# A change to a kernel

A Trainium2 kernel in raw Bass. Each change is traced through the code before it is run; then its result is given, and at the end why.

## The inputs

From the reference program:

~~~python
kernel_name = 'mk_flamingo_gated_d2_seqx_r4_fb84e5'
~~~

The reference program's inputs, by name, type and shape:

~~~text
x: float32 [16, 100, 512]
ctx_512: float32 [16, 361, 128]
g_xattn: float32 [2]
g_ffn: float32 [2]
L0_xattn_Wq: float32 [2048, 512]
L0_xattn_w_kc_q: float32 [16, 128, 384]
L0_xattn_w_kc_kv: float32 [16, 128, 128]
L0_xattn_W_qr: float32 [16, 384, 64]
L0_xattn_W_kr: float32 [16, 128, 64]
L0_xattn_Wo: float32 [512, 2048]
L0_ffn_w_gate: float32 [2048, 512]
L0_ffn_w_up: float32 [2048, 512]
L0_ffn_w_down: float32 [512, 2048]
L1_xattn_Wq: float32 [512, 512]
L1_xattn_Wkv_expand: float32 [1024, 128]
L1_xattn_Wout: float32 [512, 512]
L1_ffn_Wr: float32 [512, 7]
L1_ffn_br: float32 [7]
L1_ffn_gate_bias: float32 [7]
L1_ffn_Wup: float32 [7, 512, 512]
L1_ffn_bup: float32 [7, 512]
L1_ffn_Wgate: float32 [7, 512, 512]
L1_ffn_bgate: float32 [7, 512]
L1_ffn_Wdown: float32 [7, 512, 512]
L1_ffn_bdown: float32 [7, 512]
L1_ffn_Wsu: float32 [512, 512]
L1_ffn_bsu: float32 [512]
L1_ffn_Wsg: float32 [512, 512]
L1_ffn_bsg: float32 [512]
L1_ffn_Wsd: float32 [512, 512]
L1_ffn_bsd: float32 [512]
~~~

## The kernel

This version passes the check below. Parts that the changes do not touch are left out, as marked.

~~~python
from contextlib import ExitStack
import concourse.bass as bass
from concourse import mybir
from concourse.alu_op_type import AluOpType as ALU
F32 = mybir.dt.float32
F32R = mybir.dt.float32r
BF16 = mybir.dt.bfloat16
I32 = mybir.dt.int32
ACT = mybir.ActivationFunctionType
AX = mybir.AxisListType
B, S, D = 16, 100, 512
L, DC = 361, 128
LE = L + L % 2
KC = D // 128
EPS = 1e-5
H0, DK, CQ, R = 16, 128, 384, 64
PAIRS = H0 // 2
CB = CQ // 128
LC, LCN = 121, 3
HB = B // 2
HT = HB * S
NT = 400
GB = NT // S
# ... lines 24 to 29 left out
class Core:
    def __init__(self, nc, ctx):
        self.nc, self.ctx, self.stage_sems = nc, ctx, []
        self.x_all = self.sbuf("residual", [128, B, D])
# ... lines 34 to 36 left out
        self.eps = self.sbuf("eps", [128, 1])
        self.gates = self.sbuf("tanh_gates", [128, 4])
        self.mv_all = self.sbuf("mean_var", [128, B, 2])
        self.rstd_all = self.sbuf("rstd", [128, B])
        self.nmr_all = self.sbuf("minus_mean_rstd", [128, B])
        self.stats_all = self.sbuf("bn_stats", [128, B, 6])
        self.std_all = self.sbuf("std", [128, B])
        self.mv, self.rstd, self.nmr, self.stats, self.std = (
            a[0:S] for a in (self.mv_all, self.rstd_all, self.nmr_all, self.stats_all, self.std_all))
        self.wscale, self.winv = self.sbuf("ffn_w_scale", [128, 3]), self.sbuf("ffn_w_inverse", [128, 3])
        self.packed = (range(0, HT // 128), range(HT // 128, PT))
        self.tile_out = [nc.alloc_semaphore(f"x_tile_stored{t}") for t in range(PT)]
# ... lines 49 to 52 left out
    def load_rows(self, sp, x_next, b):
        sp.wait_ge(self.tile_out[min(b, PT - 1)], 16)
        sp.dma_start(self.x[:, b, :], x_next[b * S:(b + 1) * S, :]).then_inc(self.rows_in[b // GB], 16)
    def spin(self, pe, bank, count):
        for _ in range(count):
            pe.matmul(self.ps[:, bank, 0:128], self.ident[:], self.ident[:], start=True, stop=True)
    def sem(self, name):
        s = self.nc.alloc_semaphore(name)
        self.stage_sems.append(s)
        return s
# ... lines 63 to 66 left out
class NormSems:
    def __init__(self, core, tag):
        self.bn = core.sem(tag + "_bn")
        self.var = core.sem(tag + "_var")
        self.std = core.sem(tag + "_std")
        self.rstd = core.sem(tag + "_rstd")
def norm_stats_dve(dve, core, s, tiles):
    for t in tiles:
        dve.bn_stats(core.stats[:, t, :], core.x[:, t, :]).then_inc(s.bn, 1)
    for k, t in enumerate(tiles):
        dve.wait_ge(s.bn, k + 1)
        dve.bn_aggr(core.mv[:, t, :], core.stats[:, t, :]).then_inc(s.var, 1)
    norm_rstd_dve(dve, core, s.std, s.rstd, tiles)
def norm_rstd_dve(dve, core, std, rstd, tiles, earlier=0, all_rows=False):
    lo, hi = tiles.start, tiles.stop
    dve.wait_ge(std, earlier + 1)
    rows = slice(0, 128 if all_rows else S)
    mean, v, y = core.mv_all[rows, lo:hi, 0], core.mv_all[rows, lo:hi, 1], core.rstd_all[rows, lo:hi]
    tmp, m = core.std_all[rows, lo:hi], core.nmr_all[rows, lo:hi]
    steps = [
        lambda: dve.reciprocal(y, tmp),
        lambda: dve.tensor_tensor(tmp, y, y, ALU.mult),
        lambda: dve.scalar_tensor_tensor(out=tmp, in0=v, scalar=EPS, in1=tmp, op0=ALU.add, op1=ALU.mult),
        lambda: dve.tensor_scalar(tmp, tmp, -0.5, 1.5, ALU.mult, ALU.add),
        lambda: dve.tensor_tensor(y, y, tmp, ALU.mult),
        lambda: dve.scalar_tensor_tensor(out=m, in0=mean, scalar=-1.0, in1=y,
                                         op0=ALU.mult, op1=ALU.mult),
    ]
# ... lines 95 to 100 stand in the diff
                   ACT.Sqrt, bias=core.eps[0:S, 0:1]).then_inc(s.std, 1)
def latent_attention(core, x_in, x_rows, ctx_in, g_x, g_f, w_pack, rope_q, rope_k, w_ffn, w_quant):
    nc, ps = core.nc, core.ps
    tag = "la_"
    RUNS = 2 * PAIRS
    with ExitStack() as own:
        def sb(name, shape, dt=F32):
            return core.sbuf(tag + name, shape, dt, own)
        def sem(name):
            return core.sem(tag + name)
# ... lines 111 to 136 left out
        FIRST_SUM, EACH_SUM, FIRST_SIGN, EACH_SIGN = 1, 6, PAIRS + 1, 5
        raw_all = wts[1][:, 0:HB * LCN * DC].rearrange("p (b c d) -> p b c d", b=HB, c=LCN)
        CUTS = (3 * 128, 3 * 128 - HT % 128)
        RUN = 2 * CB * NT
        XN_AT = 4 * (HT - CUTS[1])
# ... lines 142 to 145 left out
        xn = [flat[0:S, i * RUN + XN_AT:i * RUN + XN_AT + D] for i in range(2)]
# ... lines 147 to 153 stand in the diff
        w_first, w_in = sem("first_weights_in"), [sem(f"weights_in{i}") for i in range(2)]
# ... lines 155 to 179 left out
        TILES0 = HT // 128
# ... lines 181 to 194 left out
        def chunks_of(n, again):
            first, each = (FIRST_SIGN, EACH_SIGN) if again else (FIRST_SUM, EACH_SUM)
# ... lines 197 to 209 left out
        def outs_at(n):
            lo = 13 if ends_half(n) else 15
# ... lines 212 to 219 left out
        def ctx_of(n, run, low):
            lo, hi = tokens_of(n, run)
            each = 2 * (hi - lo)
            return ctx_all[:, run, low * each:(low + 1) * each].rearrange("p (h s) -> p h s", h=2)
        def pieces(n, b):
            for run in range(2):
                lo, hi = (max(a, c) for a, c in zip(tokens_of(n, run), (b * S, 0)))
                hi = min(hi, (b + 1) * S)
# ... lines 228 to 233 left out
        def delta(n, run, k):
            lo, hi = (v + n // PAIRS * HT for v in tokens_of(n, run))
# ... lines 236 to 266 left out
        with nc.Block() as block:
            @block.sync
            def _(sp):
                sp.dma_start(core.x_all[:, 0:GB, :], x_in[:, 0:GB, :]).then_inc(x_loaded[0], 16)
                sp.dma_start(wts[0][:, 0:W_R], w_pack[0, :, 0:W_R]).then_inc(w_first, 16)
                sp.dma_start(core.x_all[:, GB:HB, :], x_in[:, GB:HB, :]).then_inc(x_loaded[1], 16)
# ... lines 273 to 278 left out
                def load_chunk(c):
                    m, lo, width = chunks[c]
# ... lines 281 to 293 left out
                def refill_signs(n, which):
                    for c in chunks_of(n, True)[which]:
                        m, lo, width = chunks[c]
# ... lines 297 to 332 left out
            def _(pool):
# ... lines 334 to 657 left out
            def _(act):
                def norm(t):
                    if t % HB >= 2:
                        act.wait_ge(x_t, t - 1)
                    act.activation(xn[t % 2], core.x[:, t, :], ACT.Identity, bias=core.nmr[:, t:t + 1],
                                   scale=core.rstd[:, t:t + 1]).then_inc(normed, 1)
# ... lines 664 to 688 left out
                def std(part):
                    ts = slice(PARTS[part].start, PARTS[part].stop)
                    act.wait_ge(x_var, PARTS[part].stop)
                    act.activation(core.std[:, ts], core.mv[:, ts, 1], ACT.Sqrt,
                                   bias=core.eps[0:S, 0:1]).then_inc(x_std, 1)
                def chunk(n, k):
                    for again in (False, True):
# ... lines 696 to 698 left out
                        m, lo, width = chunks[c]
# ... lines 700 to 707 left out
                def pair(n):
# ... lines 709 to 735 left out
                    for s in slots(n):
                        if s < ITEMS:
# ... lines 738 to 740 left out
                            act.activation(prob[:, s % 4, 0:L], ps[0:S, s % 2, 0:L], ACT.Exp,
                                           bias=nmax[:, s % 4:s % 4 + 1],
# ... lines 743 to 808 left out
            def _(dve):
                def stats(t):
# ... lines 811 to 828 left out
                def rope(n, u, c):
# ... lines 830 to 835 left out
                    if starts_half(n) and k == 0:
                        dve.wait_ge(x_t, n // PAIRS * HB + HB)
# ... lines 838 to 896 left out
                def pair(n):
# ... lines 898 to 915 left out
                    if n == RUNS - 1:
                        for t in core.packed[0]:
                            dve.wait_ge(x_bn, B + t + 1)
                            dve.bn_aggr(core.mv_all[:, t, :], core.stats_all[:, t, :]).then_inc(x_var, 1)
# ... lines 920 to 935 left out
                    qk_low(n, 0, 1)
# ... lines 937 to 943 stand in the diff
                                              negate=True).then_inc(s_max, 1)
# ... lines 945 to 969 left out
                        if s == TILE_AT + 2 and tile_of(n) is not None:
                            t = tile_of(n)
                            dve.wait_ge(f_add, t + 1)
                            dve.bn_stats(core.stats_all[:, t, :], core.x_all[:, t, :]).then_inc(x_bn, 1)
# ... lines 974 to 1024 left out
PT = -(-B * S // 128)
FIRST = 4
def rows_of_tile(t):
    return min(128, B * S - t * 128)
def quantised_ffn(core, w_quant, x_next, shared, w_att, ctx_in):
# ... lines 1030 to 1032 left out
    with ExitStack() as own:
        def sb(name, shape, dt=F32):
            return core.sbuf(tag + name, shape, dt, own)
        def sem(name):
            return core.sem(tag + name)
# ... lines 1038 to 1041 left out
        xmax, xscale, xinv = sb("x_max", [128, PT]), sb("x_scale", [128, PT]), sb("x_inverse", [128, PT])
        gscale, uscale = sb("gate_scale", [128, PT]), sb("up_scale", [128, PT])
# ... lines 1044 to 1047 left out
        XB = 3
        xn, xq = sb("xn", [128, XB, D]), sb("xn_quant", [128, 2, D], BF16)
        h = sb("hidden", [128, 2, DI])
        hq = sb("hidden_quant", [128, 2, DI], BF16)
# ... lines 1052 to 1059 stand in the diff
        g_psum, u_psum, g_out, u_out = sem("gate_psum"), sem("up_psum"), sem("gate_out"), sem("up_out")
        h_part = sem("h_part_absmax")
# ... lines 1062 to 1066 left out
        def psx(t):
            n = rows_of_tile(t)
# ... lines 1069 to 1073 left out
        with nc.Block() as block:
            @block.sync
            def _(sp):
# ... lines 1077 to 1080 left out
                for t in range(PT):
                    sp.wait_ge(o_add, t + 1)
                    n = rows_of_tile(t)
                    sp.dma_start(x_next[t * 128:t * 128 + n, :], core.x_all[0:n, t, :]).then_inc(core.tile_out[t], 16)
# ... lines 1085 to 1087 left out
            def _(pool):
                pool.memset(rnd[:], ROUND).then_inc(consts, 1)
# ... lines 1090 to 1096 stand in the diff
                                       core.nmr_all[0:n, t:t + 1], ALU.mult, ALU.add).then_inc(n_done, 1)
                for t in range(FIRST):
                    norm(t)
                for t in range(FIRST, PT):
                    n = rows_of_tile(t)
                    norm(t)
                    pool.wait_ge(n_inv, t + 1)
                    pool.tensor_scalar(xn[0:n, t % XB, :], xn[0:n, t % XB, :], xinv[0:n, t:t + 1], ROUND,
# ... lines 1105 to 1107 left out
            def _(pe):
                def turn_x(t):
# ... lines 1110 to 1119 left out
                    mm.then_inc(x_t, 1)
# ... lines 1121 to 1146 left out
                def narrow(t):
                    n = rows_of_tile(t)
# ... lines 1149 to 1152 left out
                    pe.wait_ge(x_done, min(PT, t + FIRST))
                    pe.wait_ge(t_out, t * 2 + 2)
                    for i in range(IC):
# ... lines 1156 to 1162 stand in the diff
                for t in range(PT):
                    widen(t, range(NC - 1))
                    if t:
                        turn(t - 1)
                        if t + FIRST - 1 < PT:
# ... lines 1168 to 1171 left out
                turn(PT - 1)
# ... lines 1173 to 1183 stand in the diff
                def widen(t, c):
                    n = rows_of_tile(t)
# ... lines 1186 to 1190 left out
                def turn(t):
                    n = rows_of_tile(t)
# ... lines 1193 to 1197 left out
                def scaled(t):
                    n, par = rows_of_tile(t), t % 2
# ... lines 1200 to 1207 stand in the diff
                    act.wait_ge(n_inv, t + 1)
                    act.activation(xn[0:n, t % XB, :], xn[0:n, t % XB, :], ACT.Identity, bias=rnd[0:n, 0:1],
# ... lines 1210 to 1216 stand in the diff
                    for c in range(NC - 1):
                        widen(t, c)
                    if t:
                        turn(t - 1)
                        if t + FIRST - 1 < PT:
# ... lines 1222 to 1224 left out
                turn(PT - 1)
            @block.vector
            def _(dve):
# ... lines 1228 to 1242 left out
                def x_quantise(t):
                    n = rows_of_tile(t)
                    dve.wait_ge(n_mul, t + 1)
                    if t >= 2:
                        dve.wait_ge(x_t, t - 1)
# ... lines 1248 to 1279 left out
                def add(t):
                    n = rows_of_tile(t)
                    dve.wait_ge(o_psum, t + 1)
                    x = core.x_all[0:n, t, :]
                    dve.scalar_tensor_tensor(out=x, in0=ps[0:n, 6 + t % 2, :], scalar=oscale[0:n, t % 2:t % 2 + 1],
                                             in1=x, op0=ALU.mult, op1=ALU.add).then_inc(o_add, 1)
                def batch_stats(g, half):
                    dve.wait_ge(core.rows_in[g], 16 * GB)
                    for b in range(2):
# ... lines 1289 to 1295 stand in the diff
                    x_scales(t)
# ... lines 1297 to 1311 stand in the diff
                        widen(t, c)
# ... lines 1313 to 1318 stand in the diff
                                    batch_stats(g, steps.index(t - 1))
                    h_scales(t)
                    if t + FIRST < PT:
# ... lines 1322 to 1327 stand in the diff
    return wa
# ... lines 1329 to 1357 left out
def causal_attention(core, wa, x_next):
    nc, ps = core.nc, core.ps
    tag = "ca_"
    with ExitStack() as own:
        def sb(name, shape, dt=F32):
            return core.sbuf(tag + name, shape, dt, own)
        def sem(name):
            return core.sem(tag + name)
        w, lat = wa.all, wa.lat[0:S]
        xn = sb("xn", [S, 2, D])
# ... lines 1368 to 1376 left out
        maskb, identb = sb("mask_bf16", [S, 2, S], BF16), sb("identity_bf16", [S, S], BF16)
# ... lines 1378 to 1384 stand in the diff
        v_psum, v_out = sem("v_psum"), sem("v_out")
# ... lines 1386 to 1389 left out
        o_psum, o_add, n_bn, late_bn = sem("out_psum"), sem("out_added"), sem("new_bn"), sem("late_bn")
        LATE, LATE_AT = B - GB, 4
        ITEMS = B * KC
# ... lines 1393 to 1398 stand in the diff
                 ("q", 1), ("k", 3), ("q", 2), ("v", 0), ("q", 3), ("v", 1), ("v", 2), ("v", 3)]
        NF = len(FRONT)
        def front_bank(k):
            return 6 + k % 2
        def score_banks(j):
            return slice(j % 2 * 2, j % 2 * 2 + 2)
# ... lines 1405 to 1412 left out
        def front_at(s):
            return (s // NF + 1, s % NF) if s < NF * (GROUPS - 1) else None
        with nc.Block() as block:
            @block.sync
            def _(sp):
                for b in (LATE + 1, LATE + 2, LATE, LATE + 3):
# ... lines 1419 to 1424 stand in the diff
                                   pattern=[[-1, S]], channel_multiplier=1).then_inc(mask_zero, 1)
                pool.memset(even[:], 0.0).then_inc(parity, 1)
                pool.wait_ge(parity, 1)
                for h in range(HPB):
                    pool.memset(even[h * HD:(h + 1) * HD, h % 2:h % 2 + 1], 1.0).then_inc(consts, 1)
                    pool.wait_ge(consts, 1 + h)
                pool.wait_ge(mask_zero, 2)
# ... lines 1432 to 1451 stand in the diff
                    if piece and FRONT[piece[1]][0] == "x":
                        t = piece[0] * GB + FRONT[piece[1]][1] + 2
                        if t < min(B, (piece[0] + 1) * GB + 2):
                            norm(t)
# ... lines 1456 to 1458 left out
            def _(pe):
                def front(g, k, n):
                    kind, i = FRONT[k]
                    bank = front_bank(n)
                    if n >= 2:
                        kind2, i2 = FRONT[(n - 2) % NF]
                        pe.wait_ge(*reader(kind2, (n - 2) // NF, i2))
                    if kind == "x":
                        t = g * GB + i
                        pe.wait_ge(normed, t + 1)
                        for c in range(KC):
                            mm = pe.transpose(ps[:, bank, c * S:(c + 1) * S], xn[:, t % 2, c * 128:(c + 1) * 128],
                                              core.ident[0:S, 0:S])
                        mm.then_inc(x_t, 1)
                    elif kind == "k":
                        pe.wait_ge(l_out, g + 1)
                        pe.matmul(ps[:, bank, 0:NT], w[:, A_K + i * 128:A_K + (i + 1) * 128],
                                  latt[:, g * GB:(g + 1) * GB, :].rearrange("p b s -> p (b s)"),
                                  start=True, stop=True).then_inc(k_psum, 1)
                    elif kind == "q":
                        pe.wait_ge(x_low, (g + 1) * GB)
                        for c in range(KC):
                            for j, (a, x) in enumerate(((wa.qh, xth), (wa.qh, xtl), (wa.ql, xth))):
                                mm = pe.matmul(ps[:, bank, 0:NT], a[:, c, i * 128:(i + 1) * 128], x[:, c, :],
                                               start=(c == 0 and j == 0), stop=(c == KC - 1 and j == 2))
                        mm.then_inc(q_psum, 1)
                    else:
                        pe.matmul(ps[0:S, bank, :], latt[:, g * GB + i, :], w[:, A_V:A_ALL],
                                  start=True, stop=True).then_inc(v_psum, 1)
# ... lines 1488 to 1523 left out
                def out(b):
                    pe.wait_ge(m_low, b + 1)
                    for c in range(KC):
                        for k, (a, m) in enumerate(((oh, wa.oh), (oh, wa.ol), (ol, wa.oh))):
# ... lines 1528 to 1530 left out
                for g in range(GROUPS):
# ... lines 1532 to 1538 stand in the diff
                pe.wait_ge(l_out, GROUPS)
                for s in range(SLOTS):
# ... lines 1541 to 1547 left out
                    if piece:
                        front(piece[0], piece[1], NF + s)
# ... lines 1550 to 1552 left out
            def _(act):
                def front(g, k, n):
                    kind, i = FRONT[k]
                    bank = front_bank(n)
                    if kind == "x":
                        t = g * GB + i
                        act.wait_ge(x_t, t + 1)
                        if g:
                            act.wait_ge(q_psum, g * KC)
                        act.copy(xth[:, :, i * S:(i + 1) * S],
                                 ps[:, bank, 0:KC * S].rearrange("p (c s) -> p c s", c=KC)).then_inc(x_high, 1)
                    elif kind == "k":
                        act.wait_ge(k_psum, g * KC + i + 1)
                        if g >= 2:
                            act.wait_ge(s_psum, (g - 1) * GB * KC)
                        for h in range(2):
                            act.activation(kt[:, g % 2, i, :, h, :],
                                           ps[:, bank, 0:NT].rearrange("p (b s) -> p b s", b=GB), ACT.Copy,
                                           scale=even[:, h:h + 1]).then_inc(k_out, 1)
                    elif kind == "q":
                        act.wait_ge(q_psum, g * KC + i + 1)
                        if g >= 2:
                            act.wait_ge(s_psum, (g - 1) * GB * KC)
                        act.activation(qt[:, g % 2, i, :], ps[:, bank, 0:NT], ACT.Copy,
                                       scale=float(HD) ** -0.5).then_inc(q_out, 1)
                    else:
                        b = g * GB + i
                        act.wait_ge(v_psum, b + 1)
                        if b >= VR:
                            act.wait_ge(m_psum, b - VR + 1)
                        act.copy(v[:, b % VR, :], ps[0:S, bank, :]).then_inc(v_out, 1)
# ... lines 1584 to 1592 left out
                def high(b):
                    act.wait_ge(m_psum, b + 1)
                    if b >= 2:
# ... lines 1596 to 1606 stand in the diff
                    act.copy(latt[:, g * GB:(g + 1) * GB, :].rearrange("p b s -> p (b s)"),
                             ps[:, g, 0:NT]).then_inc(l_out, 1)
                for k in range(NF):
                    front(0, k, k)
                for s in range(SLOTS):
                    piece = front_at(s - 1) if s else None
                    if piece:
                        front(piece[0], piece[1], NF + s - 1)
                    if 0 <= s - TURN_AT < ITEMS:
# ... lines 1616 to 1623 stand in the diff
            def _(dve):
                def front(g, k, n):
                    kind, i = FRONT[k]
                    bank = front_bank(n)
                    if kind == "x":
                        dve.wait_ge(x_high, g * GB + i + 1)
                        dve.tensor_tensor(xtl[:, :, i * S:(i + 1) * S],
                                          ps[:, bank, 0:KC * S].rearrange("p (c s) -> p c s", c=KC),
                                          xth[:, :, i * S:(i + 1) * S].bitcast(F32), ALU.subtract).then_inc(x_low, 1)
# ... lines 1633 to 1661 left out
                def stats(t):
# ... lines 1663 to 1680 stand in the diff
                        stats(LATE + s - LATE_AT)
                    if s == LATE_AT + GB:
                        dve.wait_ge(late_bn, 2 * GB)
# ... lines 1684 to 1690 stand in the diff
                    if piece:
                        front(piece[0], piece[1], NF + s - 1)
# ... lines 1693 to 1696 left out
                    if s >= STATS_AT and (s - STATS_AT) % KC == 0:
# ... lines 1698 to 1703 stand in the diff
UP, GATE, DOWN = range(MATS)
BT = 128
BN = 2 * BT
N_TOK = B * S
ROWS = N_TOK + BT
# ... lines 1709 to 1711 left out
NP = (RT - E) // 2
NS = RT - 2 * NP
RB = NP + NS
# ... lines 1715 to 1717 left out
OWN = 6
XR = OWN + 2 * KC
# ... lines 1720 to 1747 left out
    return next(j for j in range(SH, BLOCKS) if is_pair(j) and version_of(j) == v)
# ... lines 1749 to 1752 left out
def expert_ffn(core, w_exp, b_exp, b_down, w_router, b_router, order, tokens, out):
    nc, ps = core.nc, core.ps
    tag = "ex_"
    rows = nc.dram_tensor("normed_rows", (ROWS, D), F32).ap()
    table = nc.dram_tensor("slot_table", (BT * RT, 2), I32).ap()
    with ExitStack() as own:
        def sb(name, shape, dt=F32):
            return core.sbuf(tag + name, shape, dt, own)
        def sem(name):
            return core.sem(tag + name)
        raw = sb("raw_weights", [128, MATS, KC * D])
        wh, wl = sb("weights_high", [128, MATS, KC * D], F32R), sb("weights_low", [128, MATS, KC * D], F32R)
        xn_own = sb("xn", [S, OWN, D])
# ... lines 1766 to 1780 left out
        bias, bsel = sb("biases", [128, EA, 2 * KC]), sb("block_biases", [128, RB + 1, 2 * KC])
# ... lines 1782 to 1789 left out
        one, two, hit = sb("first", [S, B, E]), sb("second", [S, B, E]), sb("hit", [S, B, E])
        both, earlier = sb("chosen", [S, B, E]), sb("earlier_in_tile", [S, B, E])
        top = sb("top", [S, B])
        before, ones = sb("before", [S, S]), sb("ones", [S, 128])
        count, upto = sb("count", [128, E, B]), sb("count_upto", [128, E, B])
        restart = sb("restart", [128, E, B])
        tiles, pairs, odd = sb("tiles", [128, E]), sb("pairs", [128, E]), sb("odd_tile", [128, E])
# ... lines 1797 to 1806 left out
        ns = NormSems(core, tag)
# ... lines 1808 to 1811 left out
        small_in, consts, tri_one = sem("small_in"), sem("consts"), sem("before_one")
        bias_zero, bias_split, pg_zero, pg_split = sem("bias_zero"), sem("bias_split"), sem("probs_zero"), sem("probs_split")
        normed = [sem("normed_even"), sem("normed_odd")]
        x_t, x_out = sem("x_transposed"), [sem("x_t_out_even"), sem("x_t_out_odd")]
        x_routed, lt_out, lg_done = sem("x_routed"), sem("logits_t_out"), sem("logits_done")
        rows_out = [sem(f"rows_out{k}") for k in range(XR)]
# ... lines 1818 to 1854 left out
        def xn(t):
            k = t % XR
            if k < OWN:
                return xn_own[:, k, :]
            m, k = divmod(k - OWN, KC)
            return raw[0:S, GATE + m, k * D:(k + 1) * D]
# ... lines 1861 to 1871 left out
        with nc.Block() as block:
            @block.sync
            def _(sp):
# ... lines 1875 to 1879 left out
                def rows_of(j):
                    n = tiles_of(j)
                    last = min(B - 1, (BN * j + BT * n - 1) // S)
# ... lines 1883 to 1899 left out
                for t in range(B):
                    sp.wait_ge(normed[t % 2], t // 2 + 1)
                    sp.dma_start(rows[t * S:(t + 1) * S, :], xn(t)).then_inc(rows_out[t % XR], 16)
# ... lines 1903 to 1908 left out
                sp.wait_ge(consts, 2)
                sp.dma_start(rows[N_TOK:ROWS, :], zero[:]).then_inc(rows_pad, 16)
# ... lines 1911 to 1946 left out
            def _(act):
# ... lines 1948 to 1958 left out
                def row_norm(t):
                    if t >= XR:
                        act.wait_ge(rows_out[t % XR], 16 * (t // XR))
                        act.wait_ge(x_t, t - XR + 1)
                    act.activation(xn(t), core.x[:, t, :], ACT.Identity, bias=core.nmr[:, t:t + 1],
                                   scale=core.rstd[:, t:t + 1]).then_inc(normed[1], 1)
                def turned(t):
                    g = t // GB
                    act.wait_ge(x_t, t + 1)
# ... lines 1968 to 1980 left out
                def up_high(j):
                    n = width(j)
                    act.wait_ge(bias_ready, 1 if j < SH else 2)
                    for c in range(KC):
                        act.wait_ge(u_psum, j * KC + c + 1)
                        dst = uh if is_pair(j) else us
                        act.activation(dst[:, c, :], upb(j, c, n), ACT.Identity, bias=bias_of(j, UP, c)).then_inc(u_high, 1)
                        if c == 1 and (j == 0 or new_weights(j)):
                            high(version_of(j), GATE)
                def gate(j):
                    n = width(j)
                    for c in range(KC + 1):
                        if c < KC:
# ... lines 1994 to 1996 left out
                            act.activation(sg[:, c % 2, 0:n], gateb(c, n), ACT.Silu, bias=bias_of(j, GATE, c)).then_inc(g_silu, 1)
# ... lines 1998 to 2008 left out
                def first_out(j):
                    tile = first_tile(j)
# ... lines 2011 to 2022 stand in the diff
                        logits(t // GB - 1)
# ... lines 2024 to 2048 left out
            def _(dve):
                done = [0]
                def step(ins):
                    done[0] += 1
                    ins.then_inc(step_done, 1)
                    dve.wait_ge(step_done, done[0])
# ... lines 2055 to 2249 left out
                def own():
                    blocks_e = [128, RB, E]
                    at, last = seq[:, E + NP:E + RB], odd_end[:, E - 1:E]
# ... lines 2253 to 2281 left out
                    dve.tensor_scalar(owner[:], owner[:], float(E - 1), None, ALU.min).then_inc(owners, 1)
# ... lines 2283 to 2289 left out
                def choose_biases():
                    blocks_e = [128, RB, E]
                    for k in range(2 * KC):
                        step(dve.tensor_tensor(past[:], mine[:], bias[:, 0:E, k].unsqueeze(1).to_broadcast(blocks_e), ALU.mult))
# ... lines 2294 to 2299 left out
                def turned(t):
                    g = t // GB
                    dve.wait_ge(x_t, t + 1)
                    if g >= 2:
# ... lines 2304 to 2314 stand in the diff
                dve.wait_ge(small_in, 80)
                dve.wait_ge(bd_in, 48)
                dve.tensor_copy(bsel[:, 0, :], bias[:, E, :]).then_inc(bias_ready, 1)
# ... lines 2318 to 2321 left out
                dve.wait_ge(consts, 6)
# ... lines 2323 to 2328 left out
                for j in range(BLOCKS):
                    if j == SH:
                        dve.wait_ge(tab_in, 16)
                    work, steps = {0: (placing, 4), 1: (owning, 2), 2: (owning, 2),
# ... lines 2333 to 2350 left out
                    if j + 2 < BLOCKS:
# ... lines 2352 to 2370 stand in the diff
                pool.memset(before[:], 1.0).then_inc(tri_one, 1)
                pool.wait_ge(tri_one, 2)
                pool.affine_select(out=before[:], in_=before[:], compare_op=ALU.is_gt, fill=0.0, base=0,
                                   pattern=[[1, S]], channel_multiplier=-1).then_inc(consts, 1)
                pool.memset(restart[:], 1.0).then_inc(tri_one, 1)
                pool.wait_ge(tri_one, 3)
                pool.memset(restart[:, :, 0:1], 0.0).then_inc(consts, 1)
# ... lines 2378 to 2441 left out
            def _(pe):
# ... lines 2443 to 2562 left out
                def turn_x(t):
                    pe.wait_ge(normed[t % 2], t // 2 + 1)
# ... lines 2565 to 2569 left out
                    mm.then_inc(x_t, 1)
# ... lines 2571 to 2587 left out
                def rank():
                    pe.wait_ge(consts, 5)
                    pe.wait_ge(chosen, 1)
# ... lines 2591 to 2597 stand in the diff
                        pe.wait_ge(small_in, 80)
                    if t % GB == 1 and t > GB:
# ... lines 2600 to 2621 left out
        core = Core(nc, ctx)
# ... lines 2623 to 2637 left out
def layouts(np, inputs):
# ... lines 2639 to 2683 left out
    bias = np.stack([np.concatenate([a["L1_ffn_" + n], a["L1_ffn_" + m][None]], 0)
# ... lines 2685 to 2706 left out
~~~

## The check

Each version is built for the chip and then run in the instruction-level simulator with its race detector on. The run must end, and the outputs must be finite and agree with the reference within bounds. A version can fail by a data race, a semaphore race, a deadlock, NaN or inf, wrong values, a read of memory that it has not written, or a refusal by the build. The simulator fills memory that was never written with NaN and refuses most reads of bytes that still belong to an earlier tile. The race detector takes semaphore waits and drains, with what follows from them, as order. Queue order serves between TensorE's matmuls and transposes, except in the row-tile case below; on another engine it does not order a compute instruction's write after an earlier compute instruction's read, whatever the distance. It also counts as data races, when nothing orders them, two engines on one PSUM bank and 32-partition quadrant, reads included; two matmuls from different row tiles of one tiling mode into one bank and quadrant; and two Pool instructions in which different Q7 cores both read or both write the same 16 partitions, the cores being counted from each operand's start partition. A wait on an engine's compute instruction covers its earlier compute instructions. Most reads of SBUF or PSUM bytes last written under another tensor's name are refused, padding included.

## Change 1, to the kernel above

~~~diff
--- before.py
+++ after.py
@@ -95,6 +95,34 @@
     for k, step in enumerate(steps):
         step().then_inc(rstd, 1)
         dve.wait_ge(rstd, earlier * len(steps) + k + 1)
+ROOTS = 16
+GUESS = float(0x5F3759DF)
+def root_steps(dve, core, roots, tiles, earlier=0, all_rows=False):
+    lo, hi = tiles.start, tiles.stop
+    rows = slice(0, 128 if all_rows else S)
+    mean, v, y = core.mv_all[rows, lo:hi, 0], core.mv_all[rows, lo:hi, 1], core.rstd_all[rows, lo:hi]
+    tmp, m = core.std_all[rows, lo:hi], core.nmr_all[rows, lo:hi]
+    newton = [
+        lambda: dve.tensor_tensor(tmp, y, y, ALU.mult),
+        lambda: dve.scalar_tensor_tensor(out=tmp, in0=v, scalar=EPS, in1=tmp, op0=ALU.add, op1=ALU.mult),
+        lambda: dve.tensor_scalar(tmp, tmp, -0.5, 1.5, ALU.mult, ALU.add),
+        lambda: dve.tensor_tensor(y, y, tmp, ALU.mult),
+    ]
+    steps = [
+        lambda: dve.tensor_scalar(m, v, EPS, None, ALU.add),
+        lambda: dve.tensor_scalar(y.bitcast(I32), m.bitcast(I32), 1, None, ALU.logical_shift_right),
+        lambda: dve.tensor_scalar(y.bitcast(I32), y.bitcast(I32), -1.0, GUESS, ALU.mult, ALU.add),
+    ] + 3 * newton + [
+        lambda: dve.scalar_tensor_tensor(out=m, in0=mean, scalar=-1.0, in1=y,
+                                         op0=ALU.mult, op1=ALU.mult),
+    ]
+    for k, step in enumerate(steps):
+        step().then_inc(roots, 1)
+        dve.wait_ge(roots, earlier * ROOTS + k + 1)
+        yield
+def go_on(work, n=ROOTS):
+    for _ in range(n):
+        next(work, None)
 def norm_stats_act(act, core, s, tiles):
     act.wait_ge(s.var, len(tiles))
     act.activation(core.std[:, tiles.start:tiles.stop], core.mv[:, tiles.start:tiles.stop, 1],
@@ -147,7 +175,7 @@
         x_loaded, const_ready = [sem(f"x_loaded{i}") for i in range(3)], sem("const_ready")
         kv_loaded, tab_q, tab_k, gates_in = sem("kv_loaded"), sem("rope_q_in"), sem("rope_k_in"), sem("gates_in")
         gates, ident_zero = sem("gates"), sem("ident_zero")
-        x_bn, x_var, x_std, x_rstd = sem("x_bn"), sem("x_var"), sem("x_std"), sem("x_rstd")
+        x_bn, x_var, x_std, x_rstd, x_roots = (sem("x_" + n) for n in ("bn", "var", "std", "rstd", "tile_roots"))
         turn, kept, kv_roped = sem("turn"), sem("kept"), sem("kv_roped")
         kv_t, kv_high, kv_low = sem("kv_transposed"), sem("kv_high"), sem("kv_low")
         normed, x_t, x_high, x_low = sem("normed"), sem("x_transposed"), sem("x_high"), sem("x_low")
@@ -937,7 +965,12 @@
                     rope(n, 3, 0)
                     if n == 0:
                         norm_rstd_dve(dve, core, x_std, x_rstd, PARTS[2], 2)
+                    if n == RUNS - 1:
+                        dve.wait_ge(x_var, B + TILES0)
+                        rooting = root_steps(dve, core, x_roots, range(TILES0), 0, True)
                     for s in slots(n):
+                        if n == RUNS - 1:
+                            go_on(rooting, 1)
                         if s < ITEMS:
                             dve.wait_ge(s_psum, n * ITEMS + s + 1)
                             dve.tensor_reduce(nmax[:, s % 4:s % 4 + 1], ps[0:S, s % 2, 0:L], AX.X, ALU.max,
@@ -1052,8 +1085,9 @@
         hqt = sb("hidden_quant_t", [128, 2, IC, 128], BF16)
         wa = AttentionWeights(core, shared)
         loaded = [sem(f"w_loaded{i}") for i in range(3)]
-        consts, var, std, rstd = sem("consts"), sem("mean_var"), sem("std"), sem("rstd")
-        n_bn = sem("x_stats")
+        consts, var, rstd = sem("consts"), sem("mean_var"), sem("rstd")
+        n_bn, b_var = sem("x_stats"), sem("batch_mean_var")
+        BATCH_ROOT = 10
         n_done, n_max, n_scale, n_inv, n_mul, n_q = (sem(n) for n in (
             "normed", "x_absmax", "x_scale", "x_inverse", "x_scaled", "x_quant"))
         x_t, x_done, scales = sem("x_transposed"), sem("x_t_out"), sem("scales")
@@ -1090,7 +1124,8 @@
                 pool.tensor_copy(identb[:], core.ident[:]).then_inc(consts, 1)
                 def norm(t):
                     n = rows_of_tile(t)
-                    pool.wait_ge(rstd, 6 if t < core.packed[1][0] else 12)
+                    if t >= core.packed[1][0]:
+                        pool.wait_ge(rstd, ROOTS)
                     if t >= XB:
                         pool.wait_ge(n_q, t - XB + 1)
                     pool.tensor_scalar(xn[0:n, t % XB, :], core.x_all[0:n, t, :], core.rstd_all[0:n, t:t + 1],
@@ -1156,7 +1191,7 @@
                         mm = pe.matmul(ps[0:n, 6 + t % 2, :], hqt[:, t % 2, i, 0:n], wq[:, DOWN, i * D:(i + 1) * D],
                                        start=(i == 0), stop=(i == IC - 1))
                     mm.then_inc(o_psum, 1)
-                core.spin(pe, 0, 18)
+                core.spin(pe, 0, 8)
                 pe.wait_ge(consts, 2)
                 for t in range(FIRST):
                     turn_x(t)
@@ -1173,11 +1208,6 @@
                 narrow(PT - 1)
             @block.scalar
             def _(act):
-                def root(lo, hi, earlier):
-                    if earlier:
-                        act.wait_ge(var, earlier)
-                    act.activation(core.std_all[:, lo:hi], core.mv_all[:, lo:hi, 1], ACT.Sqrt,
-                                   bias=core.eps[:, 0:1]).then_inc(std, 1)
                 def x_turned(t):
                     act.wait_ge(x_t, t + 1)
                     act.copy(xqt[:, :, cols(t)], psx(t)).then_inc(x_done, 1)
@@ -1200,8 +1230,6 @@
                     act.wait_ge(h_small, t * 3 + 2)
                     act.activation(h[0:n, par, :], h[0:n, par, :], ACT.Identity, bias=rnd[0:n, 0:1],
                                    scale=hinv[0:n, par:par + 1]).then_inc(h_mul, 1)
-                lo = core.packed[1][0]
-                root(0, lo, 0)
                 act.wait_ge(consts, 2)
                 for t in range(FIRST):
                     n = rows_of_tile(t)
@@ -1210,7 +1238,6 @@
                                    scale=xinv[0:n, t:t + 1]).then_inc(n_mul, 1)
                     if t:
                         x_turned(t - 1)
-                root(lo, PT, PT - lo)
                 x_turned(FIRST - 1)
                 for t in range(PT):
                     act.wait_ge(scales, 2 * t + 2)
@@ -1289,7 +1316,6 @@
                         b += g * GB + 2 * half
                         dve.bn_stats(core.stats[:, b, :], core.x[:, b, :]).then_inc(n_bn, 1)
                 lo = core.packed[1][0]
-                norm_rstd_dve(dve, core, std, rstd, range(lo), 0, True)
                 dve.tensor_scalar(dscale[:], core.wscale[:, DOWN:DOWN + 1], core.gates[:, 2:3], None,
                                   ALU.mult).then_inc(n_bn, 1)
                 for t in range(FIRST):
@@ -1297,15 +1323,9 @@
                     if t:
                         x_quantise(t - 1)
                 x_quantise(FIRST - 1)
-                for k in range(1, len(core.packed)):
-                    for t in core.packed[k]:
-                        n = rows_of_tile(t)
-                        dve.bn_stats(core.stats_all[0:n, t, :], core.x_all[0:n, t, :]).then_inc(n_bn, 1)
-                for t in range(lo, PT):
-                    n = rows_of_tile(t)
-                    dve.wait_ge(n_bn, t - lo + 2)
-                    dve.bn_aggr(core.mv_all[0:n, t, :], core.stats_all[0:n, t, :]).then_inc(var, 1)
-                norm_rstd_dve(dve, core, std, rstd, range(lo, PT), 1, True)
+                LATE_STATS = {(0, 1): 2, (0, 2): 2, (0, 3): 1, (1, 0): 1, (1, 1): 1}
+                seen = lo
+                late, first = root_steps(dve, core, rstd, range(lo, PT), 0, True), root_steps(dve, core, rstd, range(GB), 1)
                 for t in range(PT):
                     dve.wait_ge(scales, 2 * t + 2)
                     for c in range(NC):
@@ -1313,6 +1333,20 @@
                         if c == 0 and FIRST <= t + FIRST - 1 < PT:
                             if t:
                                 x_quantise(t + FIRST - 1)
+                        for i in range(seen, seen + LATE_STATS.get((t, c), 0)):
+                            n = rows_of_tile(i)
+                            dve.bn_stats(core.stats_all[0:n, i, :], core.x_all[0:n, i, :]).then_inc(n_bn, 1)
+                        seen += LATE_STATS.get((t, c), 0)
+                        if (t, c) == (1, 2):
+                            for i in range(lo, PT):
+                                n = rows_of_tile(i)
+                                dve.wait_ge(n_bn, i - lo + 2)
+                                dve.bn_aggr(core.mv_all[0:n, i, :], core.stats_all[0:n, i, :]).then_inc(var, 1)
+                            dve.wait_ge(var, PT - lo)
+                        if (t, c) in ((1, 3), (2, 0), (2, 1)):
+                            go_on(late, 6)
+                        if t == BATCH_ROOT + 1:
+                            go_on(first, 4)
                         if c == 1:
                             for g, steps in enumerate(((7, 8), (11, 12))):
                                 if t - 1 in steps:
@@ -1322,6 +1356,11 @@
                         x_scales(t + FIRST)
                     if t:
                         add(t - 1)
+                    if t == BATCH_ROOT:
+                        dve.wait_ge(n_bn, PT - lo + 1 + GB)
+                        for b in range(GB):
+                            dve.bn_aggr(core.mv[:, b, :], core.stats[:, b, :]).then_inc(b_var, 1)
+                        dve.wait_ge(b_var, GB)
                     h_quantise(t)
                 batch_stats(1, 1)
                 add(PT - 1)
@@ -1378,7 +1417,7 @@
         even = sb("head_is_even", [128, 2])
         mx, sm, rs = sb("maxima", [S, 4, HPB]), sb("sums", [S, 4, HPB]), sb("rsums", [S, 4, HPB])
         mask_zero, consts, parity = sem("mask_zero"), sem("consts"), sem("parity")
-        var, std, rstd = sem("mean_var"), sem("std"), sem("rstd")
+        var, rstd = sem("mean_var"), sem("rstd")
         normed, x_t, x_high, x_low = sem("normed"), sem("x_transposed"), sem("x_high"), sem("x_low")
         l_t, l_out = sem("latents_transposed"), sem("latents_t_out")
         q_psum, q_out, k_psum, k_out = sem("q_psum"), sem("q_out"), sem("k_psum"), sem("k_out")
@@ -1393,6 +1432,7 @@
         TURN_AT, MIX_AT, OUT_AT = 3, 7, 9
         STATS_AT = OUT_AT + 2
         SLOTS = ITEMS + STATS_AT - KC + 1
+        NEXT_AT = SLOTS - 6
         T_BANK, M_BANK = 4, 5
         O_BANK = M_BANK
         FRONT = [("x", 0), ("x", 1), ("x", 2), ("x", 3), ("k", 0), ("k", 1), ("q", 0), ("k", 2),
@@ -1419,6 +1459,15 @@
                     core.load_rows(sp, x_next, b)
             @block.gpsimd
             def _(pool):
+                def norm(t):
+                    if t >= 2:
+                        pool.wait_ge(x_t, t - 1)
+                    if t >= GB:
+                        pool.wait_ge(rstd, 2 * ROOTS if t >= LATE else ROOTS)
+                    pool.tensor_scalar(xn[:, t % 2, :], core.x[:, t, :], core.rstd[:, t:t + 1],
+                                       core.nmr[:, t:t + 1], ALU.mult, ALU.add).then_inc(normed, 1)
+                norm(0)
+                norm(1)
                 pool.memset(mask[:], 0.0).then_inc(mask_zero, 1)
                 pool.wait_ge(mask_zero, 1)
                 pool.affine_select(out=mask[:], in_=mask[:], compare_op=ALU.is_ge, fill=FAR, base=0,
@@ -1432,20 +1481,12 @@
                 pool.tensor_copy(identb[:], core.ident[0:S, 0:S]).then_inc(consts, 1)
                 for h in range(2):
                     pool.tensor_copy(maskb[:, h, :], mask[:]).then_inc(consts, 1)
-                pool.wait_ge(rstd, 6)
-                def norm(t):
-                    if t >= 2:
-                        pool.wait_ge(x_t, t - 1)
-                    if t >= LATE:
-                        pool.wait_ge(rstd, 12)
-                    pool.tensor_scalar(xn[:, t % 2, :], core.x[:, t, :], core.rstd[:, t:t + 1],
-                                       core.nmr[:, t:t + 1], ALU.mult, ALU.add).then_inc(normed, 1)
                 def normalise(j):
                     pool.wait_ge(s_rec, j + 1)
                     k = p[:, j % PR, :].rearrange("p (h s) -> p h s", h=HPB)
                     pool.tensor_tensor(k, k, rs[:, j % 4, :].unsqueeze(2).to_broadcast([S, HPB, S]),
                                        ALU.mult).then_inc(s_norm, 1)
-                for t in range(GB + 2):
+                for t in range(2, GB + 2):
                     norm(t)
                 for s in range(SLOTS):
                     piece = front_at(s)
@@ -1532,7 +1573,6 @@
                     for t in range(GB):
                         mm = pe.transpose(ps[:, g, t * S:(t + 1) * S], lat[:, g * GB + t, :], core.ident[0:S, 0:S])
                     mm.then_inc(l_t, 1)
-                core.spin(pe, 7, 12)
                 pe.wait_ge(consts, 7)
                 for k in range(NF):
                     front(0, k, k)
@@ -1596,11 +1636,6 @@
                         act.wait_ge(o_psum, b - 1)
                     act.activation(oh[:, b % 2].rearrange("p c s -> p (c s)"), ps[:, M_BANK, 0:KC * S], ACT.Copy,
                                    scale=core.gates[:, 1:2]).then_inc(m_high, 1)
-                def root(lo, hi):
-                    act.wait_ge(var, hi)
-                    act.activation(core.std[:, lo:hi], core.mv[:, lo:hi, 1], ACT.Sqrt,
-                                   bias=core.eps[0:S, 0:1]).then_inc(std, 1)
-                root(0, LATE)
                 act.wait_ge(consts, 7)
                 for g in range(GROUPS):
                     act.wait_ge(l_t, g + 1)
@@ -1616,8 +1651,6 @@
                         turn(s - TURN_AT)
                     if s < ITEMS:
                         exp(s)
-                    if s == LATE_AT + GB:
-                        root(LATE, B)
                     if s >= MIX_AT and (s - MIX_AT) % KC == 0 and (s - MIX_AT) // KC < B:
                         high((s - MIX_AT) // KC)
             @block.vector
@@ -1663,18 +1696,28 @@
                     dve.bn_stats(core.stats[:, t, :], core.x[:, t, :]).then_inc(late_bn, 1)
                 def spread(t):
                     dve.bn_aggr(core.mv[:, t, :], core.stats[:, t, :]).then_inc(var, 1)
+                for k in range(GB):
+                    front(0, k, k)
+                for t in range(GB, 2 * GB):
+                    spread(t)
                 dve.wait_ge(core.rows_in[2], 16 * GB)
                 for t in range(LATE - GB, LATE):
                     stats(t)
                 dve.wait_ge(late_bn, GB)
-                for t in range(LATE):
+                for t in range(2 * GB, LATE):
                     spread(t)
-                norm_rstd_dve(dve, core, std, rstd, range(LATE))
-                for k in range(NF):
-                    front(0, k, k)
+                dve.wait_ge(var, LATE - GB)
+                go_on(root_steps(dve, core, rstd, range(GB, LATE)))
+                last, following = root_steps(dve, core, rstd, range(LATE, B), 1), root_steps(dve, core, rstd, range(LATE), 2)
                 for s in range(SLOTS):
                     if s < ITEMS:
                         less_max(s)
+                    if s > LATE_AT + GB + 1:
+                        go_on(last, 3)
+                    if s == NEXT_AT:
+                        dve.wait_ge(var, B - GB + LATE)
+                    if s >= NEXT_AT:
+                        go_on(following, 3)
                     if s == LATE_AT:
                         dve.wait_ge(core.rows_in[3], 16 * GB)
                     if LATE_AT <= s < LATE_AT + GB:
@@ -1684,7 +1727,7 @@
                         for t in range(LATE, B):
                             spread(t)
                     if s == LATE_AT + GB + 1:
-                        norm_rstd_dve(dve, core, std, rstd, range(LATE, B), 1)
+                        dve.wait_ge(var, B - GB)
                     if 1 <= s <= ITEMS:
                         sums(s - 1)
                     piece = front_at(s - 1) if s else None
@@ -1698,6 +1741,9 @@
                         b = (s - STATS_AT) // KC
                         dve.wait_ge(o_add, b + 1)
                         dve.bn_stats(core.stats[:, b, :], core.x[:, b, :]).then_inc(n_bn, 1)
+                        if 1 <= b <= LATE:
+                            dve.wait_ge(n_bn, b)
+                            dve.bn_aggr(core.mv[:, b - 1, :], core.stats[:, b - 1, :]).then_inc(var, 1)
 E = 7
 EA = E + 1
 MATS = 3
@@ -2011,12 +2057,12 @@
                     act.wait_ge(d_psum, tile + 1)
                     y_wait(act, tile)
                     act.activation(y[:, tile % YS, :], ps[:, 4, :], ACT.Copy, scale=scale_of(j, 0)).then_inc(y_act, 1)
-                norm_stats_act(act, core, ns, range(B))
-                act.wait_ge(ns.rstd, 6)
                 row_norm(1)
                 row_norm(3)
                 for t in range(0, B, 2):
                     if t + 5 < B:
+                        if t + 5 >= B - GB:
+                            act.wait_ge(ns.rstd, ROOTS)
                         row_norm(t + 5)
                     turned(t)
                     if t % GB == 2 and t > GB:
@@ -2304,11 +2350,14 @@
                         dve.wait_ge(x_routed, g - 1)
                     dve.tensor_copy(xt[:, g % 2, :, t % GB * S:(t % GB + 1) * S],
                                     ps[:, t % 4, 0:KC * S].rearrange("p (k s) -> p k s", k=KC)).then_inc(x_out[1], 1)
-                for t in range(B):
+                for t in range(B - GB, B):
                     dve.bn_aggr(core.mv[:, t, :], core.stats[:, t, :]).then_inc(ns.var, 1)
-                norm_rstd_dve(dve, core, ns.std, ns.rstd, range(B))
+                dve.wait_ge(ns.var, GB)
+                last = root_steps(dve, core, ns.rstd, range(B - GB, B))
+                go_on(last, 4)
                 for t in range(1, B, 2):
                     turned(t)
+                    go_on(last, 4)
                     if t == 13:
                         low(0, UP)
                 block_low(0)
@@ -2352,19 +2401,24 @@
                         block_low(j + 2)
             @block.gpsimd
             def _(pool):
+                def row_norm(t):
+                    if t >= XR:
+                        pool.wait_ge(rows_out[t % XR], 16 * (t // XR))
+                        pool.wait_ge(x_t, t - XR + 1)
+                    if t >= B - GB:
+                        pool.wait_ge(ns.rstd, ROOTS)
+                    pool.tensor_scalar(xn(t), core.x[:, t, :], core.rstd[:, t:t + 1],
+                                       core.nmr[:, t:t + 1], ALU.mult, ALU.add).then_inc(normed[0], 1)
+                row_norm(0)
+                row_norm(2)
                 pool.memset(bd[:], 0.0).then_inc(bias_zero, 1)
                 pool.memset(zero[:], 0.0).then_inc(consts, 1)
                 pool.iota(tab[:].rearrange("p j c -> p (j c)"), pattern=[[0, 2 * RT]], base=N_TOK,
                           channel_multiplier=1).then_inc(tri_one, 1)
                 pool.wait_ge(tri_one, 1)
                 pool.memset(tab[:, :, 1:2].bitcast(F32), 0.0).then_inc(consts, 1)
-                pool.wait_ge(ns.rstd, 6)
-                for t in range(0, B, 2):
-                    if t >= XR:
-                        pool.wait_ge(rows_out[t % XR], 16 * (t // XR))
-                        pool.wait_ge(x_t, t - XR + 1)
-                    pool.tensor_scalar(xn(t), core.x[:, t, :], core.rstd[:, t:t + 1],
-                                       core.nmr[:, t:t + 1], ALU.mult, ALU.add).then_inc(normed[0], 1)
+                for t in range(4, B, 2):
+                    row_norm(t)
                 pool.memset(pg[:], 1.0).then_inc(consts, 1)
                 pool.memset(pgr[:].bitcast(F32), 0.0).then_inc(pg_zero, 1)
                 pool.memset(ones[:], 1.0).then_inc(consts, 1)
@@ -2591,7 +2645,7 @@
                     flat = both[:].rearrange("p b e -> p (b e)")
                     pe.matmul(ps[0:S, 6, 0:B * E], before[:], flat, start=True, stop=True)
                     pe.matmul(ps[:, 6, B * E:2 * B * E], ones[:], flat, start=True, stop=True).then_inc(ranked, 1)
-                core.spin(pe, 7, 20)
+                core.spin(pe, 7, 4)
                 for t in range(B):
                     turn_x(t)
                     if t == GB:
~~~

### Trace

1. The hunks in order.
 - `root_steps` and `go_on` are added. They work on `mv_all`, `rstd_all`, `std_all` and `nmr_all`; `ROOTS = 16`.
 - Latent stage: semaphore `x_roots` is added, with a root over tiles 0..5 spread over the slots of the last run.
 - FFN semaphores: `std` goes, `b_var` comes. Pool `norm` waits 16 for t >= 6 and nothing below. `spin` 18 becomes 8. The ACT roots go.
 - FFN DVE: late stats, aggregates and roots move into the tile loop, and the aggregates and root of batches 0..3 run at t = 10 and 11.
 - Causal stage: `std` goes and `NEXT_AT` comes. Pool norms 0 and 1 move up. The spin on bank 7 and the ACT roots go. DVE roots 4..11, then 12..15, then the next stage's 0..11.
 - Expert stage: ACT roots go, DVE roots 12..15, Pool `row_norm` starts early, `spin` 20 becomes 4.

2. `root_steps` arithmetic. The list holds 3 + 3*4 + 1 = 16 steps, equal to `ROOTS`. `m` = v + EPS, y bits = m bits >> 1, then y bits = -bits + 0x5F3759DF. The last is fp32 arithmetic on int32, and the Trainium skill says integer operands are exact only below 2^24. Is the rounding harmful? Values near 10^9 lose about 64 units of a mantissa with 2^23 steps, far below the guess's own 3%. Three Newton steps take 3% to about 0.2%, 5e-6, and then fp32 rounding. `tmp` and `y` are written before they are read. v + EPS is positive. At the end `m` is overwritten with -mean*y, which the norms use as bias.

3. Operands. The bitcasts are 4-byte to 4-byte on SBUF slices, legal for VectorE; the strided `v` is not bitcast. The shift has an integer scalar 1 and no second op. In raw-bit mode an immediate is a raw pattern, so the integer 1 has to be encoded as 1; the printed lines do not show the encoder. That is a residual risk, not a finding. Each step is followed by `dve.wait_ge(roots, earlier * ROOTS + k + 1)` before `yield`, so every in-place read-after-write is ordered even when other DVE work stands between.

4. Latent stage, n = 15. `dve.wait_ge(x_var, B + TILES0)` asks for 22: 16 batch aggregates plus tiles 0..5 (800 // 128 = 6), issued further up under the same condition. All 128 rows of those six tiles are written by `bn_aggr`. Does overwriting `rstd` and `nmr` columns 0..5 race with ACT `norm(t)`? DVE waited `x_t` for HB + HB = 16 at the start of the second half, and those transposes follow the norms. It does not race. One step is taken per slot, so 16 slots are needed. `slots` is left out. With two heads by HB = 8 batches a run has 16 items, and `if s < ITEMS` implies that slots also run past the items, so 16 trips fit.

5. FFN Pool, tiles 0..5: the wait is gone. Values come from the latent block, whose DVE waits on the last `x_roots` before the block ends; the removed `root(0, lo, 0)` likewise crossed that boundary with no wait, reading `mv_all`. The crossing rests on the block's closing order, which is not printed.

6. FFN late tiles. `LATE_STATS` sums to 2+2+1+1+1 = 7 = 13 - 6, done by (1, 1). `n_bn` is 1 from `dscale`, then 8. At (1, 2) the waits run from 2 to 8, matching tile 6 to tile 12. `var` reaches 7 and is waited. Then 6+6+6 = 18 calls cover 16 steps by (2, 1). (0, 3) and (1, 3) need NC >= 4; NC is left out. Tile 12 has 64 rows, while the root takes 128. Rows below 100 of column 12 come from the latent batch statistics. Rows 100..127 need an earlier initialiser in unprinted lines; the removed ACT root read `core.mv_all[:, lo:hi, 1]` over exactly these rows, and the removed `norm_rstd_dve(dve, core, std, rstd, range(lo, PT), 1, True)` read both the mean and the variance over them, so no new bytes are asked for.

7. Deadlock through Pool: `norm(6)` waits 16. DVE first needs tile 6 in `x_scales(t + FIRST)` at the end of t = 2, after (2, 1). Before that it needs tiles 4 and 5 only, which have no `rstd` wait; their `n_q` waits are 2 and 3, met by the prologue quantises. `x_quantise(6)` is at t = 3. There is no cycle.

8. FFN batches 0..3. `batch_stats(0, ...)` runs at t = 8 and 9, so `n_bn` = 8 + 4 = 12, equal to `PT - lo + 1 + GB` = 12. The next one, g = 1, comes at t = 12, after the wait at t = 10. `b_var` reaches 4. At t = 11, four calls for each c give 16 with NC = 4. Old readers of columns 0..3 are Pool norms 0..3, which precede DVE's own `x_scales`. `rstd` goes from 16 to 32 on the same engine after step 16 was waited, so Pool's wait of 16 still means the late root.

9. Causal prologue. Pool norms 0..3 read columns rooted in the FFN. Norms 0 and 1 now precede the memsets with shifted start partitions: `even[h * HD:...]` makes other cores write the same partitions. Is that the Pool race? `pool.wait_ge(mask_zero, 1)` and `pool.wait_ge(parity, 1)` stand between and cover the earlier norms. This closes.
 DVE: `range(GB)` fronts are exactly the four "x" pieces. ACT's front has branches for "k", "q" and "v", so these need no DVE copy; a further DVE branch could only lie in unprinted lines. DVE's x fronts need norms 0..3, none of which waits `rstd`, so `norm(4)` waiting 16 makes no cycle. `var` is 4 + 4 = 8 = LATE - GB before the root of 4..11.

10. Causal slots. Spreads of 12..15 at s = 8 take `var` to 12, waited at s = 9. `last` runs at s = 10..15, 18 calls, done at s = 15. Pool's first need, norm(12), belongs to piece (2, 2), s = 18, and waits 32. DVE at s <= 15 does not need it.
 Aggregates for the next stage begin at b = 1, s = 15, after the wait of 12, and end at b = 12, s = 59, giving 24. `wait_ge(var, B - GB + LATE)` is 24 at s = 66 (SLOTS = 72). Six slots by three calls cover 16. Before `following` overwrites `rstd` and `nmr` 0..11, DVE has waited `x_high` for every x front, which follows the transposes and so the norms. `bn_stats` into `stats[b]` follows the waited spread of b. No race is found.

11. Data for the norms: batches 8..11 are loaded under `rows_in[2]` and 12..15 under `rows_in[3]`; DVE waits on both before the roots, so Pool's `rstd` waits carry that order. For 0..7 the FFN DVE waited `rows_in[0]` and `rows_in[1]`.

12. Expert stage. `ns.var` gets 4, waited 4. Roots: 4 steps, then 4 after each of `turned(1)`, `turned(3)` and `turned(5)`, sixteen in all. `turned(5)` needs transposes 0..5, whose norms carry no `rstd` wait. ACT first waits at t = 8 (row 13), Pool at row 12. ACT's `turned(0..6)` come earlier, so the bank rotation is not starved. `row_norm(0)` and `row_norm(2)` go ahead of the memsets in the same `normed[0]` order. A left-out wait for 6 on `ns.rstd` would only be weaker.

13. Spins: they write banks that only TensorE orders, and no consumer waits on them; removing them moves time only.

14. Weighing. The riskiest new access is `following` overwriting scale and bias columns that Pool norms read. It closes with `dve.wait_ge(x_high, g * GB + i + 1)`. Counts 12, 22, 24, 16 and 32 all agree. What remains is the encoding of the shift immediate and the hidden NC and `slots`. The forecast is a pass.

Verdict before the run: it passes the check (chance of passing: 86 in 100).

### Result

The version passed the check.

## Why change 1 passed

A near version deadlocked:

~~~text
DeadlockException: Deadlock detected!
simulate(): machine quiescent with 8 timeline(s) still parked — deadlock:
  Core 0: PE waits for PL, PL waits for DVE, DVE waits for PE.
  Core 0: PE is stuck at I-16295 (EventSemaphore, just before kernel.py:1550): ca_probs_normed (Sem140) is 17 and must be >= 18. PL I-15590 (TensorTensor, kernel.py:1487) would add 1, but comes 1 instruction after I-15588, where PL is stuck; 46 more instructions would add to it.
[cut]
~~~

From that version to this one:

~~~diff
--- before.py
+++ after.py
@@ -1714,5 +1714,5 @@
                         less_max(s)
                     if s > LATE_AT + GB + 1:
-                        go_on(last, 1)
+                        go_on(last, 3)
                     if s == NEXT_AT:
                         dve.wait_ge(var, B - GB + LATE)
~~~

The riskiest place is `go_on(last, 3)` in the causal slot loop. `if s > LATE_AT + GB + 1:` makes slot 10 the first, so the sixteen steps end in slot 15. FRONT has 16 entries, so Pool meets piece (2, 2) in slot 18. There `norm(12)` waits for `2 * ROOTS`, 32, and DVE needs nothing from behind that wait to reach slot 15.

With `go_on(last, 1)` the sixteenth step falls in slot 25. Pool stops in slot 18 on its in-order queue. The message fits: I-15588 is likely `norm(12)`, and the TensorTensor that comes 1 instruction after it is the normalise that would lift `ca_probs_normed` from 17 to 18. PE waits for that 18, and DVE waits for PE, likely for scores that a slot before 25 reads, so it never issues the remaining root steps.

The deciding rule comes from the code: a root spread over slots must finish without needing anything that stands behind its own consumer's wait. That the queues of Pool and DVE are strict FIFO is from the Trainium skill's page on PSUM.

On a chip. No chip run of this version is shown, and a pass in the simulator leaves that open.

The trace in hindsight. Step 10 decided it: 18 calls over s = 10..15 cover 16 steps, before norm(12) in s = 18 waits 32. It also states that DVE up to slot 15 does not need Pool's later work, which is the point the near version loses. Step 14 ranks another access as the riskiest; that access does close on the quoted wait. Steps 4 and 6 rest on unprinted `slots` and NC, step 3 on an unprinted encoder, and step 5 on the closing order of blocks. The pass settles these doubts for the simulator: the roots finish, the shift constant works and the values agree.

To carry over. When a computation is spread over the slots of one engine's loop, compute the slot of its last step and the slot where an in-order consumer on another engine waits for it, then check that the producer can reach its last step without anything queued behind that wait.
